# A change to a kernel

A Trainium2 kernel in raw Bass. Each change is traced through the code before it is run; then its result is given, and at the end why.

## The inputs

From the reference program:

~~~python
kernel_name = 'mk_xattn_seq_d2_seqx_r8_058e45'
~~~

The reference program's inputs, by name, type and shape:

~~~text
x: float32 [8, 256, 128]
ctx_1024: float32 [8, 512, 128]
mask_BxS2_bf1: bool [8, 512]
L0_xattn_swq: float32 [128, 128]
L0_xattn_sbq: float32 [128]
L0_xattn_swk: float32 [128, 128]
L0_xattn_sbk: float32 [128]
L0_xattn_swv: float32 [128, 128]
L0_xattn_sbv: float32 [128]
L0_xattn_swo: float32 [128, 128]
L0_xattn_sbo: float32 [128]
L0_xattn_cwq: float32 [128, 128]
L0_xattn_cbq: float32 [128]
L0_xattn_cwk: float32 [128, 128]
L0_xattn_cbk: float32 [128]
L0_xattn_cwv: float32 [128, 128]
L0_xattn_cbv: float32 [128]
L0_xattn_cwo: float32 [128, 128]
L0_xattn_cbo: float32 [128]
L0_xattn_w1: float32 [128, 512]
L0_xattn_b1: float32 [512]
L0_xattn_w2: float32 [512, 128]
L0_xattn_b2: float32 [128]
L0_xattn_g1: float32 [128]
L0_xattn_be1: float32 [128]
L0_xattn_g2: float32 [128]
L0_xattn_be2: float32 [128]
L0_xattn_g3: float32 [128]
L0_xattn_be3: float32 [128]
L1_xattn_Wq: float32 [128, 128]
L1_xattn_Wk: float32 [128, 128]
L1_xattn_Wv: float32 [128, 128]
L1_xattn_Wo: float32 [128, 128]
L1_xattn_g_q: float32 [128]
L1_xattn_g_c: float32 [128]
L1_xattn_g_out: float32 [128]
~~~

## The kernel

This version passes the check below. Parts that the changes do not touch are left out, as marked.

~~~python
from contextlib import ExitStack
import numpy as np
import concourse.bass as bass
from concourse import mybir
ALU = mybir.AluOpType
ACT = mybir.ActivationFunctionType
AX = mybir.AxisListType
F32 = mybir.dt.float32
BF16 = mybir.dt.bfloat16
U8 = mybir.dt.uint8
U32 = mybir.dt.uint32
B, LQ, LK, D, H, FF, WIN = 8, 256, 512, 128, 16, 512, 64
DH = D // H
P = 128
QT = LQ // P
CT_N = LK // P
BLK = WIN
NBLK = LQ // BLK
PAD = BLK
SCALE = float(DH) ** -0.5
NEG = -1.0e30
CAP = 1.0e20
TINY = 1.0e-30
LN_EPS, RMS_EPS = 1e-5, 1e-6
QUADS = H // 4
PAIRS = (3, 2, 1)
NG = sum(PAIRS)
HALF = P // 2
LOCAL = H // 2
ROW_X = DH * NG
ROW_0 = ROW_X + 3
ROW_M = HALF - 3
STACKS = 3
KEYS = (LQ, LK, LK)
TILES = (QUADS, H, H)
MAXT = (QT * QUADS, QT * H, QT * H)
UNITS = 3 * B
class Unit:
    def __init__(self, index):
        self.index = index
        self.stage, self.batch = divmod(index, B)
        self.parity, self.stack = index % 2, index % STACKS
def unit(index):
    return Unit(index) if 0 <= index < UNITS else None
ACT_SMALL = ("XC", "Q", "K", "V", "A", "T", "H")
DVE_SMALL = ("B", "M0", "M1", "D", "O", "F")
FIRST_STEP = "XC Q K"
SECOND_STEP = "XC Q B K X X V M0 X X"
SELF = "S XC B3 S raw Q M1 K X D P0 X A S P1 X M0 O S X V P2"
LAST_SELF = ("X S XC X B3 X S raw Q X M1 D X P0 X K X S A X X P1 X S X M0 X O X X V X P2 X")
CROSS_FFN = ("X S XC X S B3 X S raw Q X S K M1 X H P0a X S D X P0b F X S X S A P1a X S sq0 O X S P1b X S V sq1 X S "
             "M0 P2a X S T sq2 X S P2b X S S P3a S")
CROSS = ("X S XC X S B3 X S raw Q X S K M1 X S P0a X S D X S P0b X S A P1a X S O X S P1b X S V sq0 X S M0 P2a "
         "X S sq1 X S P2b X S T sq2 X S P3a")
LAST_STEP = "B3 raw D A O"
ALL = (0, 1, 2, 3)
SQUARES_OF = {"sq0": (0, 1), "sq1": (2, 3), "sq2": (4, 5)}
class Step:
    def __init__(self, i):
        self.i = i
        self.main, self.nxt, self.n, self.ahead = unit(i), unit(i + 1), unit(i + 2), unit(i + 3)
        self.far = unit(i + 4)
        self.before, self.old = unit(i - 1), unit(i - 2)
        self.ffn, self.ffn_old = (u if u is not None and u.stage == 1 else None for u in (unit(i - 2), unit(i - 3)))
        self.items = [item for item in self.all_items() if item[1] is not None]
    def order(self):
        if self.i < 0:
            return FIRST_STEP if self.i == -2 else SECOND_STEP
        if self.main is None:
            return LAST_STEP
        if self.main.stage == 0:
            return SELF if self.nxt.stage == 0 else LAST_SELF
        return CROSS_FFN if self.ffn_old is not None else CROSS
    def unit_of(self, name):
        if name in ("XC", "Q", "K"):
            return self.n
        if name in ("V", "M0"):
            return self.nxt
        if name == "M1":
            return self.main
        if name in ("D", "A", "O"):
            return self.before
        if name == "B":
            return unit(0)
        return self.ffn if name == "T" else self.ffn_old
    def all_items(self):
        tile = pair = 0
        for name in self.order().split():
            if name == "S":
                yield "scores", self.main, tile
                tile += 1
            elif name == "X":
                yield "maxima", self.nxt, pair
                pair += 1
            elif name == "raw":
                yield "raw", self.before, None
            elif name in SQUARES_OF:
                far = self.far
                yield "squares", far if far is not None and far.stage == 2 else None, SQUARES_OF[name]
            elif name == "B3":
                known = self.before is not None
                yield "values", self.before, (3, ALL if known and self.before.stage == 0 else (2, 3))
            elif name[0] == "P":
                yield "values", self.main, (int(name[1]), {"": ALL, "a": (0, 1), "b": (2, 3)}[name[2:]])
            else:
                yield "act" if name in ACT_SMALL else "dve", self.unit_of(name), name
STEPS = [Step(i) for i in range(-2, UNITS + 1)]
def ring_places():
    act, dve = {}, {}
    for s in STEPS:
        for kind, u, what in s.items:
            if kind == "scores":
                act["S", u.index, what] = len(act)
            elif kind == "maxima":
                dve["X", u.index, 2 * what] = len(dve)
                dve["X", u.index, 2 * what + 1] = len(dve)
            elif kind == "act":
                act[what, u.index] = len(act)
            elif kind == "dve":
                dve[what, u.index] = len(dve)
    return act, dve
ACT_AT, DVE_AT = ring_places()
ACT_RING, DVE_RING = 2, 3
def values_before(u, quad=0, chunk=0):
    done = sum(4 if i < B else 8 for i in range(u.index))
    return done + (quad if u.stage == 0 else 2 * quad + chunk // 2)
def values_after(u):
    return values_before(u) + (4 if u.stage == 0 else 8)
STACK_LOADS = 16 * 4
def mask_loads(u):
    return 32 * ((u.index - u.stack) // STACKS - (2 * B + (u.stack - 2 * B) % STACKS - u.stack) // STACKS + 1)
def two_layer_kernel(nc, a, out):
    with ExitStack() as ctx:
        def sb(name, shape, dt=F32):
            return ctx.enter_context(nc.sbuf_tensor(name, shape, dt))
        def sem(name):
            return ctx.enter_context(nc.semaphore(name))
        aps = ctx.enter_context(nc.psum_tensor("aps", [P, ACT_RING, 1024], F32))
        dps = ctx.enter_context(nc.psum_tensor("dps", [P, DVE_RING, 512], F32))
        pv = ctx.enter_context(nc.psum_tensor("pv", [P, 512], F32))
        kst = [sb(f"kst{i}", [P, LOCAL, LK], BF16) for i in range(STACKS)]
        qst = [sb(f"qst{i}", [P, LOCAL, LQ], BF16) for i in range(STACKS)]
        probs = sb("probs", [P, QUADS, 4 * 1024])
        vp = [sb(f"vp{i}", [P, 4, H, 32]) for i in range(2)]
        xs = sb("xs", [P, B, QT, D])
        xn = sb("xn", [P, QT, D])
        cin = [sb(f"cin{i}", [P, CT_N, D]) for i in range(2)]
        cn = sb("cn", [P, CT_N, D])
        xc = [sb(f"xc{i}", [P, PAD + LQ + LK]) for i in range(2)]
        qf, kf = sb("qf", [P, LQ]), sb("kf", [P, LK])
        qr, kr = sb("qr", [P, LQ]), sb("kr", [P, LK])
        qs, ks = sb("qs", [P, 3, LQ], BF16), sb("ks", [P, 3, LK], BF16)
        negmax = sb("negmax", [P, QT, H])
        mcap = [sb(f"mcap{i}", [P, QT, H // 2]) for i in range(2)]
        mrest = [sb(f"mrest{i}", [P, QT, H // 2]) for i in range(2)]
        msplit = [sb(f"msplit{i}", [P, QT, P], BF16) for i in range(2)]
        mT = [sb(f"mT{i}", [3 * H // 2, LQ], BF16) for i in range(2)]
        raw = sb("raw", [P, 512])
        den, rden = sb("den", [P, 4, 8]), sb("rden", [P, 4, 8])
        att = sb("att", [P, QT, D])
        attT = sb("attT", [P, LQ])
        xb = sb("xb", [P, QT, D])
        nsq, nsum, nms, nrs = sb("nsq", [P, D]), sb("nsum", [P, 6]), sb("nms", [P, 6]), sb("nrs", [P, 6])
        minushalf, spare = sb("minushalf", [P, 8]), sb("spare", [P, 8])
        x2, x2b = sb("x2", [P, QT, D]), [sb(f"x2b{i}", [P, QT, D]) for i in range(2)]
        x2T = sb("x2T", [P, LQ])
        hT = sb("hT", [P, FF // P, LQ])
        class Norm:
            def __init__(self, name):
                self.y, self.z, self.zg = (sb(name + end, [P, QT, D]) for end in ("_y", "_z", "_zg"))
                self.bst, self.bag = sb(name + "_bst", [P, QT, 6]), sb(name + "_bag", [P, QT, 2])
                self.sq, self.ysum = sb(name + "_sq", [P, D]), sb(name + "_ysum", [P, QT])
                self.ms, self.rs = sb(name + "_ms", [P, QT]), sb(name + "_rs", [P, QT])
                self.summed, self.stats = sem(name + "_summed"), sem(name + "_stats")
                self.root, self.normed, self.scaled = sem(name + "_root"), sem(name + "_normed"), sem(name + "_scaled")
        attn_norm, ffn_norm = Norm("attn"), Norm("ffn")
        ident = sb("ident", [P, P])
        identb = sb("identb", [P, P], BF16)
        band = sb("band", [P, P], BF16)
        pick = sb("pick", [P, 72])
        win = sb("win", [P, 9, P])
        w = {f"v{s}": win[:, 3 * s + 2, :] for s in range(2)}
        w["v2"] = sb("w2v", [P, P])[:, :]
        w.update({n + str(s): sb(f"w{s}{n}", [P, P])[:, :] for s in range(3) for n in "qk"})
        wo = sb("wo", [P, 3, D])
        w1, w2 = sb("w1", [P, FF]), sb("w2", [P, FF // P, D])
        cols = sb("cols", [P, 12])
        qk_cols = sb("qk_cols", [P, 4])
        bvb = sb("bvb", [P, 2, P])
        zero = sb("zero", [P, P])
        bo2 = [sb(f"bo2{s}", [P, D]) for s in range(2)]
        rows = sb("rows", [P, 10, D])
        bob = [rows[:, s, :] for s in range(2)]
        b2b = rows[:, 2, :]
        gam = [rows[:, 3 + i, :] for i in range(4)]
        bet = [rows[:, 7 + i, :] for i in range(3)]
        kmu = sb("kmu", [B, LK], U8)
        kmask = sb("kmask", [B, LK], BF16)
        qd = nc.dram_tensor("q_parts", [P, NG, LQ], BF16).ap()
        kd = nc.dram_tensor("k_parts", [P, NG, LK], BF16).ap()
        kmd = nc.dram_tensor("key_mask_rows", [B, LK], BF16).ap()
        qd_rows = qd.rearrange("(h d) g q -> (d g) h q", d=DH)
        kd_rows = kd.rearrange("(h d) g q -> (d g) h q", d=DH)
        x_first, first_loaded = sem("x_first"), sem("first_loaded")
        consts_loaded, x_loaded = sem("consts_loaded"), sem("x_loaded")
        stack_zeroed = [sem(f"stack_zeroed{i}") for i in range(STACKS)]
        stack_rows = [sem(f"stack_rows{i}") for i in range(STACKS)]
        mask_rows = [sem(f"mask_rows{i}") for i in range(STACKS)]
        zeros_loaded = [sem(f"zeros_loaded{i}") for i in range(STACKS)]
        mask_loaded, mask_made, mask_stored = sem("mask_loaded"), sem("mask_made"), sem("mask_stored")
# ... lines 211 to 214 left out
        ctx_loaded = [sem("ctx_loaded0"), sem("ctx_loaded1")]
        squares_summed, means_made, inputs_normed = sem("squares_summed"), sem("means_made"), sem("inputs_normed")
        act_filled, act_emptied = sem("act_filled"), sem("act_emptied")
        dve_filled, dve_emptied = sem("dve_filled"), sem("dve_emptied")
# ... lines 219 to 228 left out
        SQUARES = QT + CT_N
        def alone(eng):
            eng.sem_inc(waits_passed, 1)
        def rows_in(g, first, last):
            return slice(HALF * g + first, HALF * g + last)
        def halves(t):
            return t.rearrange("p t (g l) -> p t g l", g=2)
        def by_halves(weights):
            return weights.rearrange("p (a b e) -> p b a e", b=2, e=2 * DH)
        def as_halves(weights):
            return weights.rearrange("p (b a e) -> p b a e", b=2, a=QUADS)
        def ctx_loads(u):
            return 16 * ((u.index - B) // 2 + 1)
        def in_cross(u):
            return u.index - B
        def in_last(u):
            return u.index - 2 * B
        def load_rows(eng, i):
# ... lines 247 to 261 left out
        def first_loads():
            yield win[:, :, :], a["w_in"]
            yield cols[:, :], a["columns"]
            for g in range(2):
                yield (qk_cols[rows_in(g, 0, HALF), :],
                       a["columns"][:, 0:4].rearrange("(a b e) n -> a b e n", b=2, e=2 * DH)[:, g, :, :])
        def const_loads():
            yield identb[:, :], a["c_identb"]
            yield band[:, :], a["c_mask_q"][:, 1, :]
            yield wo[:, :, :], a["w_out"]
            yield pick[:, :], a["c_pick"]
            yield rows[:, :, :], a["vectors"].rearrange("(o v) d -> o v d", o=1).to_broadcast([P, 10, D])
            yield w1[:, :], a["L0_xattn_w1"]
            yield w2[:, :, :], a["L0_xattn_w2"].rearrange("(f p) d -> p f d", p=P)
        FIRST = 16 * len(list(first_loads()))
        CONSTS = 16 * len(list(const_loads()))
        STACK_ROWS = 16 * 10
        @block.sync
        def _(sp):
# ... lines 281 to 288 left out
            def load_context(u):
                if u.index >= B + 2:
                    if u.stage == 1 or u.index - 2 < 2 * B:
                        sp.wait_ge(act_filled, ACT_AT["XC", u.index - 2] + 1)
                    else:
                        sp.wait_ge(inputs_normed, in_last(u) - 1)
                sp.dma_start(cin[u.parity][:, :, :], a["ctx_1024"][u.batch].rearrange("(t p) d -> p t d", p=P)
                             ).then_inc(ctx_loaded[u.parity], 16)
            def store_q(n):
                if n.index > 0:
                    sp.wait_ge(stacks_loaded, STACK_LOADS * n.index)
                sp.wait_ge(q_steps, 3 * n.index + 3)
                at = 0
                for count in PAIRS:
                    sp.dma_start(qd[:, at:at + count, :], qs[:, 0:count, :]).then_inc(q_stored, 16)
                    at += count
            def store_k(n):
                nk = KEYS[n.stage]
                sp.wait_ge(k_steps, 3 * n.index + 3)
                at = 0
                for part, count in enumerate(PAIRS):
                    sp.dma_start(kd[:, at:at + count, 0:nk], ks[:, part:part + 1, 0:nk].to_broadcast([P, count, nk])
                                 ).then_inc(k_stored, 16)
                    at += count
            def load_mask(n):
                if n.index >= STACKS:
                    old = unit(n.index - STACKS)
                    sp.wait_ge(act_filled, ACT_AT["S", old.index, TILES[old.stage] - 1] + 1)
                for g in range(2):
                    extra = kst[n.stack][rows_in(g, ROW_X, ROW_0), :, :]
                    if n.stage == 1 and n.batch < STACKS:
                        sp.dma_start(extra, a["c_zeros"]).then_inc(zeros_loaded[n.stack], 16)
                    elif n.stage == 2:
                        src = kmd[n.batch].rearrange("(o p k) -> o p k", o=1, p=1)
                        sp.dma_start(extra[0:1, :, :], src.to_broadcast([1, LOCAL, LK])
                                     ).then_inc(mask_rows[n.stack], 16)
# ... lines 325 to 338 left out
            def store_out(u):
                sp.wait_ge(attn_norm.scaled, u.index + 1)
                sp.dma_start(out[u.batch].rearrange("(t p) d -> p t d", p=P), attn_norm.zg[:, :, :]
                             ).then_inc(out_stored, 16)
            def load_maxima(u, half):
                mine = slice(LOCAL // 2 * half, LOCAL // 2 * half + LOCAL // 2)
                sp.wait_ge(dve_emptied, DVE_AT[f"M{half}", u.index] + 1)
                for g in range(2):
                    sp.dma_start(qst[u.stack][rows_in(g, ROW_M, HALF), mine, :], mT[half][12 * g:12 * g + 12, :]
                                 ).then_inc(mrows_loaded[half], 16)
            for s in STEPS:
# ... lines 350 to 355 left out
                if s.i == 2:
                    sp.wait_ge(mask_made, 1)
                    sp.dma_start(kmd, kmask[:, :]).then_inc(mask_stored, 16)
                if s.main is not None:
                    load_maxima(s.main, 1)
                if s.far is not None and s.far.stage > 0:
                    load_context(s.far)
                if s.n is not None:
# ... lines 364 to 367 left out
                    store_k(s.n)
                early = s.main is None or s.main.stage > 0
                if s.n is not None and early:
                    load_stacks(s.n)
                if s.nxt is not None:
                    load_maxima(s.nxt, 0)
                if s.n is not None and not early:
                    load_stacks(s.n)
                if s.old is not None and s.old.stage == 2:
                    store_out(s.old)
            store_out(unit(UNITS - 1))
            sp.wait_ge(out_stored, 16 * B)
        @block.tensor
        def _(pe):
            pe.wait_ge(x_first, 32)
            def act_entry(*key):
                at = ACT_AT[key]
                if at >= ACT_RING:
                    pe.wait_ge(act_emptied, at - ACT_RING + 1)
                return aps[:, at % ACT_RING, :]
            def dve_entry(*key):
                at = DVE_AT[key]
                if at >= DVE_RING:
                    pe.wait_ge(dve_emptied, at - DVE_RING + 1)
                return dps[:, at % DVE_RING, :]
            def one_hot(g):
                return identb[rows_in(g, 0, HALF), HALF * g:HALF * g + BLK]
# ... lines 395 to 423 left out
            def max_scores(u, n):
                if n == 0:
# ... lines 426 to 428 left out
                    if u.index < STACKS:
                        pe.wait_ge(stack_rows[u.stack], STACK_ROWS)
                    if u.stage == 1 and u.batch < STACKS:
                        pe.wait_ge(zeros_loaded[u.stack], 32)
                tile, four = n // 2 % QT, n // 4
# ... lines 434 to 456 left out
                        mm = nc.tensor.matmul(dve_entry("X", u.index, n + g),
                                              q[rows_in(g, 0, ROW_M), four, tile * P:(tile + 1) * P],
                                              k[rows_in(g, 0, ROW_M), four, :], start=True, stop=True)
                        mm.then_inc(dve_filled, 1)
            def weighted_values(u, quad, chunks):
# ... lines 462 to 467 left out
                for c in chunks:
                    for j in range(4):
# ... lines 470 to 473 left out
                        dst = region * LQ + (c * BLK if u.stage == 0 else 0)
                        mm = nc.tensor.matmul(pv[32 * j:32 * j + 32, dst:dst + n], vp[u.parity][:, c, 4 * quad + j, :],
                                              probs[:, quad, src:src + n], start=(quad == 0 and c == 0),
                                              stop=(quad == QUADS - 1 and c == 3), skip_group_check=True)
                mm.then_inc(pv_done, 1)
            def act_small(name, u):
                dst = act_entry(name, u.index)
                s = u.stage
                x, ct = xc[u.parity][:, 0:PAD + LQ], xc[u.parity][:, PAD + LQ:]
                if name == "XC":
                    if s == 2:
                        pe.wait_ge(inputs_normed, in_last(u) + 1)
                    elif s == 1:
                        pe.wait_ge(x_ready, u.index - B + 1)
                        pe.wait_ge(ctx_loaded[u.parity], ctx_loads(u))
                    elif u.index == 2:
                        pe.wait_ge(x_loaded, 16)
                    for t in range(QT):
                        src = xn[:, t, :] if s == 2 else xs[:, u.batch, t, :]
                        mm = nc.tensor.transpose(dst[:, t * P:(t + 1) * P], src, ident[:, :])
                    if s > 0:
                        for t in range(CT_N):
                            src = cn[:, t, :] if s == 2 else cin[u.parity][:, t, :]
                            mm = nc.tensor.transpose(dst[:, LQ + t * P:LQ + (t + 1) * P], src, ident[:, :])
                elif name == "Q":
                    if u.index == 0:
                        pe.wait_ge(first_loaded, FIRST)
                        pe.wait_ge(qk_weights, 6)
                    pe.wait_ge(act_emptied, ACT_AT["XC", u.index] + 1)
                    mm = nc.tensor.matmul(dst[:, 0:LQ], w[f"q{s}"], x[:, PAD:], start=True, stop=True)
                elif name == "K":
                    pe.wait_ge(act_emptied, ACT_AT["XC", u.index] + 1)
                    mm = nc.tensor.matmul(dst[:, 0:KEYS[s]], w[f"k{s}"], x[:, PAD:] if s == 0 else ct,
                                          start=True, stop=True)
                elif name == "V":
                    if u.index == 0:
                        pe.wait_ge(pads_set, 2)
                        pe.wait_ge(v_weights, 1)
                    pe.wait_ge(act_emptied, ACT_AT["XC", u.index] + 1)
                    for c in range(4):
                        src = x[:, c * BLK:c * BLK + P] if s == 0 else ct[:, c * P:(c + 1) * P]
# ... lines 515 to 529 left out
            def dve_small(name, u):
# ... lines 531 to 538 left out
                elif name == "D":
                    pe.wait_ge(raw_copied, u.index + 1)
                    for t in range(QT):
                        for r in range(2):
                            at = (2 * t + r) * 72
                            mm = nc.tensor.matmul(dst[:, at:at + 72], raw[:, r * LQ + t * P:r * LQ + (t + 1) * P],
                                                  pick[:, :], start=True, stop=True)
                elif name == "O":
                    pe.wait_ge(act_emptied, ACT_AT["A", u.index] + 1)
                    for t in range(QT):
                        mm = nc.tensor.matmul(dst[:, t * D:(t + 1) * D], attT[:, t * P:(t + 1) * P], wo[:, s, :],
                                              start=True, stop=True)
                elif name in ("M0", "M1"):
                    half = int(name[1])
                    pe.wait_ge(m_steps[half], 5 * u.index + 5)
# ... lines 554 to 563 left out
            for s in STEPS:
                for kind, u, what in s.items:
# ... lines 566 to 569 left out
                    elif kind == "values":
                        weighted_values(u, *what)
                    elif kind == "act":
                        act_small(what, u)
                    elif kind == "dve":
                        dve_small(what, u)
        @block.scalar
        def _(act):
            act.wait_ge(power_set, 1)
            nc.scalar.copy(spare[:, :], minushalf[:, :])
            act.wait_ge(stack_zeroed[0], 2)
            load_rows(act, 0)
            act.wait_ge(first_loaded, FIRST)
            def entry(*key):
                act.wait_ge(act_filled, ACT_AT[key] + 1)
                return aps[:, ACT_AT[key] % ACT_RING, :]
            def exponentials(u, t):
                src = entry("S", u.index, t)
                quad, part = (t, 0) if u.stage == 0 else (t // 4, t % 4)
                if part % 2 == 0 and u.index > 0:
                    old = unit(u.index - 1)
                    act.wait_ge(pv_done, values_before(old, quad, 0 if old.stage == 0 else 2 if u.stage == 0 else part) + 1)
                nc.scalar.activation(probs[:, quad, part * 1024:(part + 1) * 1024], src, ACT.Exp, scale=SCALE
                                     ).then_inc(act_emptied, 1)
            def take(name, u):
                s = u.stage
                src = entry(name, u.index)
                if name == "XC":
                    n = LQ if s == 0 else LQ + LK
                    nc.scalar.copy(xc[u.parity][:, PAD:PAD + n], src[:, 0:n]).then_inc(act_emptied, 1)
                elif name in ("Q", "K"):
                    n = LQ if name == "Q" else KEYS[s]
                    dst, parts, steps, stored = (qf, qs, q_steps, q_stored) if name == "Q" else (kf, ks, k_steps, k_stored)
                    if u.index > 0:
                        act.wait_ge(steps, 3 * u.index)
                        act.wait_ge(stored, 48 * u.index)
                    for to in (dst[:, 0:n], parts[:, 0, 0:n]):
                        if s == 2:
                            ins = nc.scalar.copy(to, src[:, 0:n])
                        else:
                            col = 2 * s + (name == "K")
                            ins = nc.scalar.activation(to, src[:, 0:n], ACT.Identity, bias=qk_cols[:, col:col + 1])
                    ins.then_inc(act_emptied, 1)
                elif name == "V":
                    if u.index < 2:
                        act.wait_ge(values_set, 2)
                    else:
                        act.wait_ge(pv_done, values_after(unit(u.index - 2)))
                    for gg in range(2):
                        first = 4 * gg
                        ins = nc.scalar.copy(
                            vp[u.parity][:, :, :, :].rearrange("p c (r h) e -> p (c r) h e", r=2)
                            [:, :, first:first + 4, 16 * gg:16 * gg + DH],
                            src[:, 0:512].rearrange("p (c r h d) -> p (c r) h d", c=4, r=2, d=DH)
                            [:, :, first:first + 4, :])
                    ins.then_inc(act_emptied, 1)
                elif name == "A":
                    if u.index > 0:
                        act.wait_ge(dve_filled, DVE_AT["O", u.index - 1] + 1)
                    nc.scalar.copy(attT[:, :], src[:, 0:LQ]).then_inc(act_emptied, 1)
                elif name == "T":
                    nc.scalar.copy(x2T[:, :], src[:, 0:LQ]).then_inc(act_emptied, 1)
                elif name == "H":
                    if u.batch > 0:
                        act.wait_ge(dve_filled, DVE_AT["F", u.index - 1] + 1)
                    for f in range(FF // P):
                        ins = nc.scalar.activation(hT[:, f, :], src[:, f * LQ:(f + 1) * LQ], ACT.Gelu,
                                                   bias=cols[:, 6 + f:7 + f])
                    ins.then_inc(act_emptied, 1)
            def copy_raw(u):
                act.wait_ge(pv_done, values_after(u))
                if u.index > 0:
                    act.wait_ge(dve_filled, DVE_AT["D", u.index - 1] + 1)
                nc.scalar.copy(raw[:, :], pv[:, :]).then_inc(raw_copied, 1)
            def square_inputs(u, which):
                if which[0] == 0:
                    act.wait_ge(x_ready, u.index - B + 1)
                    act.wait_ge(ctx_loaded[u.parity], ctx_loads(u))
                    if u.batch > 0:
                        act.wait_ge(means_made, 2 * in_last(u))
                for k in which:
                    src = xs[:, u.batch, k, :] if k < QT else cin[u.parity][:, k - QT, :]
                    if in_last(u) * SQUARES + k > 0:
                        act.wait_ge(squares_summed, in_last(u) * SQUARES + k)
                    nc.scalar.activation(nsq[:, :], src, ACT.Square, accum_out=nsum[:, k:k + 1]
                                         ).then_inc(squares_summed, 1)
            for s in STEPS:
                for kind, u, what in s.items:
                    if kind == "scores":
                        exponentials(u, what)
                    elif kind == "act":
                        take(what, u)
                    elif kind == "raw":
                        copy_raw(u)
                    elif kind == "squares":
                        square_inputs(u, what)
        @block.vector
        def _(dve):
            nc.vector.memset(minushalf[:, :], -0.5).then_inc(power_set, 1)
            nc.vector.memset(zero[:, :], 0.0).then_inc(zero_set, 1)
            nc.vector.memset(kst[2][:, :, :].bitcast(U32), 0).then_inc(stack_zeroed[2], 1)
            nc.vector.memset(qst[2][:, :, :].bitcast(U32), 0).then_inc(stack_zeroed[2], 1)
            dve.wait_ge(first_loaded, FIRST)
            for s in range(3):
                for i, n in enumerate("qk"):
                    dst, src = as_halves(w[n + str(s)]), by_halves(win[:, 3 * s + i, :])
                    if s == 2:
                        ins = nc.vector.tensor_scalar(dst, src, cols[:, 4 + i:5 + i], None, ALU.mult)
                    else:
                        ins = nc.vector.tensor_copy(dst, src)
                    ins.then_inc(qk_weights, 1)
            nc.vector.tensor_scalar(w["v2"], win[:, 8, :], cols[:, 5:6], None, ALU.mult).then_inc(v_weights, 1)
            for i in range(2):
                nc.vector.memset(xc[i][:, 0:PAD], 0.0).then_inc(pads_set, 1)
            dve.wait_ge(zero_set, 1)
            for s in range(2):
                nc.vector.tensor_scalar(bvb[:, s, :], zero[:, :], cols[:, 10 + s:11 + s], None, ALU.add
                                        ).then_inc(bias_cols, 1)
            for i in range(2):
                nc.vector.memset(vp[i][:, :, :, :], 0.0).then_inc(zero_set, 1)
            for i in range(2):
                dve.wait_ge(zero_set, 2 + i)
                for gg in range(2):
                    for r in range(2):
                        heads = slice(4 * (2 * r + gg), 4 * (2 * r + gg) + 4)
                        ins = nc.vector.memset(vp[i][:, :, heads, 16 * gg + DH:16 * gg + 2 * DH], 1.0)
                ins.then_inc(values_set, 1)
            def make_key_mask():
                dve.wait_ge(mask_loaded, 16)
                nc.vector.tensor_scalar(kmask[:, :], kmu[:, :], -NEG, NEG, ALU.mult, ALU.add).then_inc(mask_made, 1)
            def entry(*key):
                dve.wait_ge(dve_filled, DVE_AT[key] + 1)
                return dps[:, DVE_AT[key] % DVE_RING, :]
# ... lines 703 to 716 left out
            def take(name, u):
                s = u.stage
                src = entry(name, u.index)
                if name == "B":
                    dve.wait_ge(consts_loaded, CONSTS)
                    nc.vector.tensor_tensor(bo2[0][:, :], src[:, 0:D], bob[0], ALU.add).then_inc(bias_made, 1)
                    nc.vector.tensor_tensor(bo2[1][:, :], src[:, D:2 * D], bob[1], ALU.add).then_inc(dve_emptied, 1)
                elif name == "D":
                    both = src[:, 0:4 * 72].rearrange("p (g c) -> p g c", g=4)
# ... lines 726 to 731 left out
                    nc.vector.tensor_tensor(
                        att[:, :, :].rearrange("p t (r h d) -> p (t r) h d", r=2, d=DH),
                        both[:, :, 0:64].rearrange("p g (h d) -> p g h d", d=DH),
                        rden[:, :, :].rearrange("p g (h o) -> p g h o", o=1).to_broadcast([P, 4, 8, DH]),
                        ALU.mult).then_inc(dve_emptied, 1)
                elif name in ("M0", "M1"):
                    half = int(name[1])
                    if u.index > 0:
                        dve.wait_ge(mrows_loaded[half], 32 * u.index)
                    nc.vector.tensor_copy(mT[half][:, :], src.bitcast(BF16)[0:3 * H // 2, 0:LQ]).then_inc(dve_emptied, 1)
                elif name in ("O", "F"):
                    chain, other = (attn_norm, xb) if name == "O" else (ffn_norm, x2b[u.parity])
                    count = u.index if name == "O" else in_cross(u)
                    if name == "O":
# ... lines 746 to 751 left out
                    nc.vector.tensor_tensor(chain.y[:, :, :].rearrange("p t d -> p (t d)"), src[:, 0:QT * D],
                                            other[:, :, :].rearrange("p t d -> p (t d)"), ALU.add
                                            ).then_inc(dve_emptied, 1)
                    dve.wait_ge(dve_emptied, DVE_AT[name, u.index] + 1)
                    for t in range(QT):
                        if s == 2:
                            nc.vector.tensor_tensor_reduce(chain.sq[:, :], chain.y[:, t, :], chain.y[:, t, :], 1.0, 0.0,
                                                           ALU.mult, ALU.add, chain.ysum[:, t:t + 1]
                                                           ).then_inc(chain.stats, 1)
                            if t < QT - 1:
                                dve.wait_ge(chain.stats, QT * count + t + 1)
                        else:
                            nc.vector.bn_stats(chain.bst[:, t, :], chain.y[:, t, :]).then_inc(chain.summed, 1)
                    if s < 2:
                        for t in range(QT):
                            dve.wait_ge(chain.summed, QT * count + t + 1)
                            alone(dve)
                            nc.vector.bn_aggr(chain.bag[:, t, :], chain.bst[:, t, :]).then_inc(chain.stats, 1)
            for s in STEPS:
                if s.i == 1:
                    make_key_mask()
                for kind, u, what in s.items:
                    if kind == "maxima":
                        maximum(u, 2 * what)
                        maximum(u, 2 * what + 1)
                    elif kind == "dve":
                        take(what, u)
        @block.gpsimd
        def _(pool):
            for i in range(2):
                nc.gpsimd.memset(kst[i][:, :, :].bitcast(U32), 0).then_inc(stack_zeroed[i], 1)
                nc.gpsimd.memset(qst[i][:, :, :].bitcast(U32), 0).then_inc(stack_zeroed[i], 1)
            for i in range(2):
                nc.gpsimd.memset(msplit[i][:, :, :], 0.0).then_inc(split_set, 1)
            pool.wait_ge(split_set, 2)
            pool.wait_ge(power_set, 1)
            def rows_of(t):
                return t.rearrange("p (o d) -> p o d", o=1).to_broadcast([P, QT, D])
            def split_maxima(u, half):
                steps, cap, rest = m_steps[half], halves(mcap[half][:, :, :]), halves(mrest[half][:, :, :])
                last = MAXT[u.stage] // 2 * (half + 1) - 1
                pool.wait_ge(dve_emptied, DVE_AT["X", u.index, last] + 1)
                if u.index > 0:
                    pool.wait_ge(dve_filled, DVE_AT[f"M{half}", u.index - 1] + 1)
                alone(pool)
                src = halves(negmax[:, :, H // 2 * half:H // 2 * (half + 1)])
                parts = msplit[half][:, :, 0:3 * H // 2].rearrange("p t (g i l) -> p t g i l", g=2, i=3)
                part = [parts[:, :, :, i, :] for i in range(3)]
                nc.gpsimd.tensor_scalar(cap, src, CAP, None, ALU.min).then_inc(steps, 1)
                nc.gpsimd.tensor_scalar(part[0], src, CAP, None, ALU.min).then_inc(steps, 1)
                pool.wait_ge(steps, 5 * u.index + 2)
                nc.gpsimd.tensor_tensor(rest, cap, part[0], ALU.subtract).then_inc(steps, 1)
                nc.gpsimd.tensor_tensor(part[1], cap, part[0], ALU.subtract).then_inc(steps, 1)
                pool.wait_ge(steps, 5 * u.index + 4)
                nc.gpsimd.tensor_tensor(part[2], rest, part[1], ALU.subtract).then_inc(steps, 1)
            def norm_inputs(u):
                pool.wait_ge(squares_summed, SQUARES * (in_last(u) + 1))
                alone(pool)
                nc.gpsimd.tensor_scalar(nms[:, :], nsum[:, :], 1.0 / D, RMS_EPS, ALU.mult, ALU.add
                                        ).then_inc(means_made, 1)
                pool.wait_ge(means_made, 2 * in_last(u) + 1)
                nc.gpsimd.tensor_tensor(nrs[:, :], nms[:, :], minushalf[:, 0:SQUARES], ALU.pow
                                        ).then_inc(means_made, 1)
                pool.wait_ge(means_made, 2 * in_last(u) + 2)
                pool.wait_ge(act_filled, ACT_AT["XC", u.index - 1] + 1)
                alone(pool)
                r = nrs[:, :].rearrange("p (t o) -> p t o", o=1).to_broadcast([P, SQUARES, D])
                nc.gpsimd.tensor_tensor(xn[:, :, :], xs[:, u.batch, :, :], r[:, 0:QT, :], ALU.mult)
                nc.gpsimd.tensor_tensor(cn[:, :, :], cin[u.parity][:, :, :], r[:, QT:, :], ALU.mult
                                        ).then_inc(inputs_normed, 1)
            def split(u, src, rest, parts, n, name, steps):
                pool.wait_ge(act_emptied, ACT_AT[name, u.index] + 1)
                nc.gpsimd.tensor_tensor(rest[:, 0:n], src[:, 0:n], parts[:, 0, 0:n], ALU.subtract).then_inc(steps, 1)
                nc.gpsimd.tensor_tensor(parts[:, 1, 0:n], src[:, 0:n], parts[:, 0, 0:n], ALU.subtract
                                        ).then_inc(steps, 1)
                pool.wait_ge(steps, 3 * u.index + 2)
                nc.gpsimd.tensor_tensor(parts[:, 2, 0:n], rest[:, 0:n], parts[:, 1, 0:n], ALU.subtract
                                        ).then_inc(steps, 1)
            def residual(u):
                if u.index > 0:
                    pool.wait_ge(dve_emptied, DVE_AT["O", u.index - 1] + 1)
                if u.index == 0:
                    pool.wait_ge(dve_emptied, DVE_AT["B", 0] + 1)
                    pool.wait_ge(bias_made, 1)
                    pool.wait_ge(x_loaded, 16)
                if u.stage > 0:
                    pool.wait_ge(x_ready, u.index - B + 1)
                alone(pool)
                if u.stage < 2:
                    ins = nc.gpsimd.tensor_tensor(xb[:, :, :], xs[:, u.batch, :, :], rows_of(bo2[u.stage][:, :]),
                                                  ALU.add)
                else:
                    ins = nc.gpsimd.tensor_copy(xb[:, :, :], xs[:, u.batch, :, :])
                ins.then_inc(xb_ready, 1)
            def root(chain, u, count):
                pool.wait_ge(chain.stats, QT * count + QT)
                alone(pool)
                if u.stage == 2:
                    nc.gpsimd.tensor_scalar(chain.ms[:, :], chain.ysum[:, :], 1.0 / D, RMS_EPS, ALU.mult, ALU.add
                                            ).then_inc(chain.root, 1)
                else:
                    src = chain.bag[:, :, 1:2].rearrange("p t o -> p (t o)")
                    nc.gpsimd.tensor_scalar(chain.ms[:, :], src, LN_EPS, None, ALU.add).then_inc(chain.root, 1)
                pool.wait_ge(chain.root, 2 * count + 1)
                nc.gpsimd.tensor_tensor(chain.rs[:, :], chain.ms[:, :], minushalf[:, 0:QT], ALU.pow
                                        ).then_inc(chain.root, 1)
                pool.wait_ge(chain.root, 2 * count + 2)
            def layer_norm(chain, u, count, g, dst, ready):
                root(chain, u, count)
                for t in range(QT):
                    nc.gpsimd.tensor_scalar(chain.z[:, t, :], chain.y[:, t, :], chain.bag[:, t, 0:1],
                                            chain.rs[:, t:t + 1], ALU.subtract, ALU.mult).then_inc(chain.normed, 1)
                pool.wait_ge(chain.normed, QT * count + QT)
                nc.gpsimd.tensor_tensor(chain.zg[:, :, :], chain.z[:, :, :], rows_of(gam[g]), ALU.mult
                                        ).then_inc(chain.scaled, 1)
                pool.wait_ge(chain.scaled, count + 1)
                nc.gpsimd.tensor_tensor(dst[:, :, :], chain.zg[:, :, :], rows_of(bet[g]), ALU.add
                                        ).then_inc(ready, 1)
            def finish_attention(u):
                chain = attn_norm
                if u.stage == 2:
                    if u.batch > 0:
                        pool.wait_ge(out_stored, 16 * u.batch)
                    root(chain, u, u.index)
                    for t in range(QT):
                        nc.gpsimd.tensor_scalar(chain.z[:, t, :], chain.y[:, t, :], chain.rs[:, t:t + 1], None,
                                                ALU.mult).then_inc(chain.normed, 1)
                    pool.wait_ge(chain.normed, QT * u.index + QT)
                    nc.gpsimd.tensor_tensor(chain.zg[:, :, :], chain.z[:, :, :], rows_of(gam[3]), ALU.mult
                                            ).then_inc(chain.scaled, 1)
                elif u.stage == 0:
                    layer_norm(chain, u, u.index, 0, xs[:, u.batch, :, :], x_ready)
                else:
                    if u.batch > 0:
                        pool.wait_ge(act_filled, ACT_AT["T", u.index - 1] + 1)
                    if u.batch > 1:
                        pool.wait_ge(dve_emptied, DVE_AT["F", u.index - 2] + 1)
                    layer_norm(chain, u, u.index, 1, x2, x2_steps)
                    pool.wait_ge(x2_steps, 2 * in_cross(u) + 1)
                    nc.gpsimd.tensor_tensor(x2b[u.parity][:, :, :], x2[:, :, :], rows_of(b2b), ALU.add).then_inc(x2_steps, 1)
            for s in STEPS:
                if s.main is not None:
                    split_maxima(s.main, 1)
                if s.before is not None:
                    residual(s.before)
                if s.n is not None:
                    split(s.n, qf, qr, qs, LQ, "Q", q_steps)
                    split(s.n, kf, kr, ks, KEYS[s.n.stage], "K", k_steps)
                late = s.main is not None and s.main.stage == 0
                if s.old is not None and not late:
                    finish_attention(s.old)
                if s.nxt is not None:
                    split_maxima(s.nxt, 0)
                if s.old is not None and late:
                    finish_attention(s.old)
                if s.ahead is not None and s.ahead.stage == 2:
                    norm_inputs(s.ahead)
                if s.ffn_old is not None:
                    layer_norm(ffn_norm, s.ffn_old, in_cross(s.ffn_old), 2, xs[:, s.ffn_old.batch, :, :], x_ready)
            finish_attention(unit(UNITS - 1))
def shape_constants():
    bf = np.dtype("bfloat16")
# ... lines 914 to 941 left out
def kernel(**inputs):
# ... lines 943 to 947 left out
    def take(*names):
        return [np.asarray(given.pop(n)) for n in names]
# ... lines 950 to 961 left out
    for name, value in given.items():
        value = np.ascontiguousarray(value)
        arrays[f"in_{name}_dram"] = value
        args[name] = nc.dram_tensor(f"in_{name}_dram", value.shape, _mybir.dt.from_np(value.dtype),
                                    kind="ExternalInput").ap()
    out = nc.dram_tensor("out_0_dram", (B, LQ, D), F32, kind="ExternalOutput").ap()
# ... lines 968 to 971 left out
~~~

## The check

Each version is built for the chip and then run in the instruction-level simulator with its race detector on. The run must end, and the outputs must be finite and agree with the reference within bounds. A version can fail by a data race, a semaphore race, a deadlock, NaN or inf, wrong values, a read of memory that it has not written, or a refusal by the build. The simulator fills memory that was never written with NaN and refuses most reads of bytes that still belong to an earlier tile. The race detector takes semaphore waits and drains, with what follows from them, as order. Queue order serves between TensorE's matmuls and transposes, except in the row-tile case below; on another engine it does not order a compute instruction's write after an earlier compute instruction's read, whatever the distance. It also counts as data races, when nothing orders them, two engines on one PSUM bank and 32-partition quadrant, reads included; two matmuls from different row tiles of one tiling mode into one bank and quadrant; and two Pool instructions in which different Q7 cores both read or both write the same 16 partitions, the cores being counted from each operand's start partition. A wait on an engine's compute instruction covers its earlier compute instructions. Most reads of SBUF or PSUM bytes last written under another tensor's name are refused, padding included.

## Change 1, to the kernel above

~~~diff
--- before.py
+++ after.py
@@ -46,12 +46,16 @@
 DVE_SMALL = ("B", "M0", "M1", "D", "O", "F")
 FIRST_STEP = "XC Q K"
 SECOND_STEP = "XC Q B K X X V M0 X X"
-SELF = "S XC B3 S raw Q M1 K X D P0 X A S P1 X M0 O S X V P2"
-LAST_SELF = ("X S XC X B3 X S raw Q X M1 D X P0 X K X S A X X P1 X S X M0 X O X X V X P2 X")
-CROSS_FFN = ("X S XC X S B3 X S raw Q X S K M1 X H P0a X S D X P0b F X S X S A P1a X S sq0 O X S P1b X S V sq1 X S "
-             "M0 P2a X S T sq2 X S P2b X S S P3a S")
-CROSS = ("X S XC X S B3 X S raw Q X S K M1 X S P0a X S D X S P0b X S A P1a X S O X S P1b X S V sq0 X S M0 P2a "
-         "X S sq1 X S P2b X S T sq2 X S P3a")
+SELF = "XC B3 Q raw K M1 S D S X P0 X V A P1 S M0 X S P2 X O"
+LAST_SELF = "XC S M1 K V B3 S X raw X Q X X X S P0 X P1 X P2 X S X X M0 X X D X X A X O X"
+CROSS_FFN = ("S X XC X S B3 S X Q X S raw sq0 M1 K X H X D X P0a A X P0b X S S F S X S P1a S X S P1b S X M0 S O "
+             "sq1 V X S sq2 P2a X T S P2b X S S X P3a")
+CROSS = ("XC S X B3 S X raw Q X K X S P0a X S M1 S D S X P0b S X S P1a X S S X P1b X sq0 V X A M0 S O S X S "
+         "P2a S X P2b X sq1 S S X T sq2 P3a X")
+NEXT_SELF = "XC B3 Q raw K M1 S D S X P0 X V A P1 S M0 X S P2 X O"
+FIRST_CROSS = ("XC S X B3 S X raw Q X K X S P0a X S M1 S D S X P0b S X S P1a X S S X P1b X sq0 V X A M0 S O S X S "
+               "P2a S X P2b X sq1 S S X T sq2 P3a X")
+LAST_CROSS = "S B3 S raw M1 S P0a S D S S P0b A S S P1a O S S P1b S S P2a S S P2b S S P3a"
 LAST_STEP = "B3 raw D A O"
 ALL = (0, 1, 2, 3)
 SQUARES_OF = {"sq0": (0, 1), "sq1": (2, 3), "sq2": (4, 5)}
@@ -69,7 +73,9 @@
         if self.main is None:
             return LAST_STEP
         if self.main.stage == 0:
-            return SELF if self.nxt.stage == 0 else LAST_SELF
+            return SELF if self.n.stage == 0 else NEXT_SELF if self.nxt.stage == 0 else LAST_SELF
+        if self.main.index in (B, UNITS - 1):
+            return FIRST_CROSS if self.main.index == B else LAST_CROSS
         return CROSS_FFN if self.ffn_old is not None else CROSS
     def unit_of(self, name):
         if name in ("XC", "Q", "K"):
@@ -160,7 +166,7 @@
         att = sb("att", [P, QT, D])
         attT = sb("attT", [P, LQ])
         xb = sb("xb", [P, QT, D])
-        nsq, nsum, nms, nrs = sb("nsq", [P, D]), sb("nsum", [P, 6]), sb("nms", [P, 6]), sb("nrs", [P, 6])
+        nsq, nsum, nms, nrs = sb("nsq", [P, D]), [sb(f"nsum{i}", [P, 6]) for i in range(2)], sb("nms", [P, 6]), sb("nrs", [P, 6])
         minushalf, spare = sb("minushalf", [P, 8]), sb("spare", [P, 8])
         x2, x2b = sb("x2", [P, QT, D]), [sb(f"x2b{i}", [P, QT, D]) for i in range(2)]
         x2T = sb("x2T", [P, LQ])
@@ -644,14 +650,15 @@
             def square_inputs(u, which):
                 if which[0] == 0:
                     act.wait_ge(x_ready, u.index - B + 1)
+                    if u.batch > 1:
+                        act.wait_ge(means_made, 2 * in_last(u) - 2)
+                if which[0] == QT:
                     act.wait_ge(ctx_loaded[u.parity], ctx_loads(u))
-                    if u.batch > 0:
-                        act.wait_ge(means_made, 2 * in_last(u))
                 for k in which:
                     src = xs[:, u.batch, k, :] if k < QT else cin[u.parity][:, k - QT, :]
                     if in_last(u) * SQUARES + k > 0:
                         act.wait_ge(squares_summed, in_last(u) * SQUARES + k)
-                    nc.scalar.activation(nsq[:, :], src, ACT.Square, accum_out=nsum[:, k:k + 1]
+                    nc.scalar.activation(nsq[:, :], src, ACT.Square, accum_out=nsum[u.parity][:, k:k + 1]
                                          ).then_inc(squares_summed, 1)
             for s in STEPS:
                 for kind, u, what in s.items:
@@ -807,7 +814,7 @@
             def norm_inputs(u):
                 pool.wait_ge(squares_summed, SQUARES * (in_last(u) + 1))
                 alone(pool)
-                nc.gpsimd.tensor_scalar(nms[:, :], nsum[:, :], 1.0 / D, RMS_EPS, ALU.mult, ALU.add
+                nc.gpsimd.tensor_scalar(nms[:, :], nsum[u.parity][:, :], 1.0 / D, RMS_EPS, ALU.mult, ALU.add
                                         ).then_inc(means_made, 1)
                 pool.wait_ge(means_made, 2 * in_last(u) + 1)
                 nc.gpsimd.tensor_tensor(nrs[:, :], nms[:, :], minushalf[:, 0:SQUARES], ALU.pow
~~~

### Trace

1. The hunks, in order.
   - Order strings: `SELF`, `LAST_SELF`, `CROSS_FFN` and `CROSS` are rewritten; `NEXT_SELF`, `FIRST_CROSS` and `LAST_CROSS` are new. They move entries of the `aps` and `dps` rings.
   - `Step.order` selects among seven strings.
   - `nsum` becomes two [P, 6] tensors, `nsum0` and `nsum1`.
   - `square_inputs`: `means_made` is waited to `2 * in_last(u) - 2` and only for batch > 1; `ctx_loaded` is waited at `which[0] == QT`; the accumulator goes to `nsum[u.parity]`.
   - `norm_inputs` reads `nsum[u.parity]`.

2. Selection. Steps 0..5 have `n.stage == 0` and take `SELF`; step 6 takes `NEXT_SELF` (the same text); step 7 takes `LAST_SELF`; 8 takes `FIRST_CROSS`; 9 and 10 `CROSS`; 11..18 `CROSS_FFN`; 19..22 `CROSS`; 23 `LAST_CROSS`. At step 7 `n` is unit 9, so `self.n.stage` is defined. Step 24 is still `LAST_STEP`.

3. Counts of S and X. A self main needs 4 S, a cross main 16; a self nxt needs 4 X pairs, a cross nxt 16. `SELF` has 4 S and 4 X. `LAST_SELF` has 4 S and 16 X. `CROSS_FFN` has S at 1, 2, 3, 4, then S S, S, S (8), S, S (10), S, S (12), S, S, S S (16); its X are 12 before M0 and 4 after. `CROSS` and `FIRST_CROSS` have 16 of each, 13 X before M0. `LAST_CROSS` has 16 S and needs no X. No tile is lost or repeated.

4. Does a P item come before its scores? `SELF`: P0 follows two S, P1 two, P2 four; quad 2 needs tile 2. `LAST_SELF`: P0, P1, P2 all follow the third S (tiles 0..2), which is exactly enough for P2; tile 3 serves B3 in step 8. `CROSS_FFN`: P0a and P0b follow 4 S, P1a 8, P1b 10, P2a 13, P2b 14, P3a 16; the needs are 2, 4, 6, 8, 10, 12, 14. `CROSS`: P0a follows 3 S, P0b 6, P1a 8, P1b 10, P2a 13, P2b 14, P3a 16. `LAST_CROSS`: P0a 3, P0b 6, P1a 8, P1b 10, P2a 12, P2b 14, P3a 16. Every one is covered, and B3 carries chunks (2, 3) in the following step.

5. Does M0 or M1 come too early? `split_maxima` waits for tile `MAXT // 2 * (half + 1) - 1`: half 0 needs 2 pairs for self and 8 for cross. `SELF` has exactly X X before M0; `LAST_SELF` has 10. Pool reaches `split_maxima(nxt, 0)` after both splits, whose Q and K stand earlier in each string. In cross steps it also passes `finish_attention(old)`, which needs O(i-2) from step i-1, T(i-3) from step i-1 and F(i-4) from step i-1. None lies behind M0. M1 precedes the ninth S (third in self), where local heads 4 to 7 begin. The waits inside `scores` are left out; the order of items supports them.

6. Can V before B3 in `LAST_SELF` deadlock? V is for unit 8, and ACT waits `pv_done` to `values_after(unit(6))`, which is 28. P0..P2 of unit 6 brought 27 in step 6; B3 brings 28 in step 7. The entries are XC(9), S1, K(9), V(8), S2. PE fills V after S1 is emptied, then runs B3, which takes no ring entry and whose scores were exponentiated for step 6's last S. S2 waits for K only. ACT then passes V. The printed lines of `weighted_values` show no need for V(8); its other waits are left out. The same wait also orders the `vp[0]` write behind B3's reads.

7. Does K before Q in `LAST_SELF` break the splits? K and Q use separate `kf`/`qf`, `ks`/`qs` and steps. K's ACT write waits `k_steps >= 27` and `k_stored >= 432` for unit 9, both from step 6. Pool splits Q first, waiting for Q's entry; by then K is emptied too. `store_q` and `store_k` follow. No cycle forms.

8. `xc` reuse with XC first. XC(i+2) overwrites the buffer of unit i, whose last reader is V(i) in step i-1. ACT waits `act_filled` for XC, a later TensorE entry than V(i), which covers that read. K and Q wait for `act_emptied` of XC. XC of unit 8 at step 6 needs `x_ready >= 1`, given by unit 0 in step 2.

9. Raw, D, A, O. In every string raw precedes P0, D follows raw, A follows D and O follows A. ACT reaches raw using only ring entries issued before P0. O(before) in DVE may depend on Pool's reads of `attn_norm.y` for old (those lines are left out). Pool's late `finish_attention` in self steps comes after `split_maxima(nxt, 0)`, whose X tiles stand before O; it does not need O(before). Of the O items, `residual(before)` needs only O(before-1).

10. FFN items. T(i-2) is in `CROSS` for step 10 and in `CROSS_FFN` for 11..17, so unit 8 through unit 15 all get it. H and F run in 11..18. H precedes T, so the `x2T` read precedes T's entry, and ACT's copy waits on that entry. H's wait for F(u-1) lies in the previous step.

11. Is `nsum` still protected? Unit 16 (b=0) uses `nsum0`, 17 (b=1) `nsum1`, 18 (b=2) `nsum0` again. At b=2 ACT waits `means_made >= 2`; Pool's first pass over unit 16 reads `nsum0` and gives 1, the pow gives 2. So the read is complete. At b=7 the wait is 12, meaning b=0..5 done, and the last reader of `nsum1` is b=5. At b=1 nothing has read or written `nsum1`. All six columns are written by sq0, sq1, sq2 before Pool passes `6 * (b + 1)`. Both sides name `u.parity`, so the names agree.

12. Moved `ctx_loaded` wait. sq0 reads k = 0, 1, both `xs`; sq1 starts at k = 2, the first `cin` read, and now waits. For unit 18 in step 14, `load_context` waits `inputs_normed >= 1`, given by Pool in step 13. Sync first runs `load_maxima(main, 1)`, which needs M1. In `CROSS_FFN` sq0 stands before M1, so a context wait there could have delayed the chain; sq0 no longer has it, and sq1 stands after M1. Its `x_ready` wait for unit i+4 is i-3, reached by the ffn norm of unit i-4 in Pool's step i-1, whose F is also in step i-1. At step 12 it is 9, at step 19 it is 16. This closes.

13. Does `squares_summed` now run ahead of Pool? ACT may start b+1 before Pool has passed `6(b+1)`. Increments come from ACT alone, each preceded by a wait on the prior count, so they are ordered and the ge-wait names one crossing. `nsq` is rewritten only after the previous Square is complete.

14. `probs` reuse. S of quad 3 waits for B3 of the previous unit, which stands before it in every string: before the fourth S in self steps, before the thirteenth in cross. Quads 0..2 wait on the previous step's P items.

15. Weighing. No printed wait is left without its producer. The riskiest new accesses are V(8) ahead of B3, closed by `act.wait_ge(pv_done, values_after(unit(u.index - 2)))` with B3 free of ring slots, and the alternated `nsum`, closed by `act.wait_ge(means_made, 2 * in_last(u) - 2)`. The residual doubt lies in waits of `weighted_values`, `scores` and `maximum` that are not printed. The forecast is a pass.

Verdict before the run: it passes the check (chance of passing: 86 in 100).

### Result

The version passed the check. It also gave the right result on a Trainium2 chip.

## Why change 1 passed

A near version deadlocked:

~~~text
DeadlockException: Deadlock detected!
simulate(): machine quiescent with 10 timeline(s) still parked — deadlock:
  Core 0: ACT waits for PL, PL waits for ACT.
  Core 0: ACT is stuck at I-7916 (EventSemaphore, just before kernel.py:660): means_made (Sem141) is 0 and must be >= 2. PL I-11339 (TensorScalarPtr, kernel.py:816) would add 1, but comes 19 instructions after I-11307, where PL is stuck; 15 more instructions would add to it.
  Core 0: PL is stuck at I-11307 (TensorTensor, kernel.py:830): act_emptied (Sem144) is 194 and must be >= 195. ACT I-7924 (Activation, kernel.py:617) would add 1, but comes 5 instructions after I-7916, where ACT is stuck; 229 more instructions would add to it.
[cut]
~~~

From that version to this one:

~~~diff
--- before.py
+++ after.py
@@ -167,5 +167,5 @@
         attT = sb("attT", [P, LQ])
         xb = sb("xb", [P, QT, D])
-        nsq, nsum, nms, nrs = sb("nsq", [P, D]), sb("nsum", [P, 6]), sb("nms", [P, 6]), sb("nrs", [P, 6])
+        nsq, nsum, nms, nrs = sb("nsq", [P, D]), [sb(f"nsum{i}", [P, 6]) for i in range(2)], sb("nms", [P, 6]), sb("nrs", [P, 6])
         minushalf, spare = sb("minushalf", [P, 8]), sb("spare", [P, 8])
         x2, x2b = sb("x2", [P, QT, D]), [sb(f"x2b{i}", [P, QT, D]) for i in range(2)]
@@ -651,12 +651,13 @@
                 if which[0] == 0:
                     act.wait_ge(x_ready, u.index - B + 1)
+                    if u.batch > 1:
+                        act.wait_ge(means_made, 2 * in_last(u) - 2)
+                if which[0] == QT:
                     act.wait_ge(ctx_loaded[u.parity], ctx_loads(u))
-                    if u.batch > 0:
-                        act.wait_ge(means_made, 2 * in_last(u))
                 for k in which:
                     src = xs[:, u.batch, k, :] if k < QT else cin[u.parity][:, k - QT, :]
                     if in_last(u) * SQUARES + k > 0:
                         act.wait_ge(squares_summed, in_last(u) * SQUARES + k)
-                    nc.scalar.activation(nsq[:, :], src, ACT.Square, accum_out=nsum[:, k:k + 1]
+                    nc.scalar.activation(nsq[:, :], src, ACT.Square, accum_out=nsum[u.parity][:, k:k + 1]
                                          ).then_inc(squares_summed, 1)
             for s in STEPS:
@@ -814,5 +815,5 @@
                 pool.wait_ge(squares_summed, SQUARES * (in_last(u) + 1))
                 alone(pool)
-                nc.gpsimd.tensor_scalar(nms[:, :], nsum[:, :], 1.0 / D, RMS_EPS, ALU.mult, ALU.add
+                nc.gpsimd.tensor_scalar(nms[:, :], nsum[u.parity][:, :], 1.0 / D, RMS_EPS, ALU.mult, ALU.add
                                         ).then_inc(means_made, 1)
                 pool.wait_ge(means_made, 2 * in_last(u) + 1)
~~~

The place most likely to break is `sq0` in `CROSS_FFN`, now before `K`. `square_inputs` makes ACT wait for Pool, while Pool splits K before it reaches `norm_inputs`.

The near version shows this. At step 13 `sq0` is for unit 17, and the old `means_made` wait asked for 2. Only `norm_inputs(unit 16)` supplies it, late in Pool's step 13, after both splits. Counting the ring strings puts K of unit 15 at ACT entry 194, so its split needs `act_emptied` 195. The message has 194 and 195, with `means_made` at 0: ACT waits for Pool, Pool for a copy behind `sq0`.

Here the `u.batch > 1` wait asks for `2 * in_last(u) - 2`. Unit 17 asks for nothing. Unit 18, at step 14, asks for 2, which Pool gives late in step 13 without needing step 14's `K`.

The weaker wait is safe only because `nsum[u.parity]` alternates: a buffer returns after two units, and the count says its last reader is done. With a single `nsum`, unit 17's squares could overwrite sums Pool had not read (not run).

The rule, from code and message: an in-order engine must not wait for another's result if that engine first needs a later item of its own queue.

The trace in hindsight. The forecast was right. Step 11 decided it on the data side: b=2 waits for 2 and b=7 for 12, both recounted and correct. It did not ask whether Pool can supply those counts while ACT stands at `sq0` before `K`, the liveness risk of the move; step 12 examined only the context and `x_ready` waits there.

Step 3 is false on `CROSS` and `FIRST_CROSS`: "13 X before M0". Five of the 16 follow M0, so 11 precede it; M0 needs 8, so nothing changes. Step 14 is too general: in units 9 to 23 the thirteenth S waits for the previous unit's P3a, and only the fifteenth waits for its B3. Both stand earlier in the queue, so the conclusion holds.

Steps 5, 6 and 9 leaned on left-out lines of `scores`, `weighted_values` and the O path. The pass settles them for the simulator run, and the chip run gave the right result.

To carry over. When reordering moves an item with a cross-engine wait earlier on its queue, list what the supplying engine must pass first and check that none of it comes from items now behind the wait. If the wait is loosened to fix this, check that the buffer has enough copies for the looser count.
